# Start-up of batch 0: tensor-engine warm-up, reordered key and query projections, moved Q bank, and matching Scalar and GpSimd order

A Trainium2 kernel in raw Bass, reviewed for correctness before it was run.

## The reference

~~~python
import numpy as np
import jax
import jax.numpy as jnp
def _softmax(x, axis=-1):
    return jax.nn.softmax(x, axis=axis)
def _gelu(x):
    return jax.nn.gelu(x, approximate=True)
def _silu(x):
    return jax.nn.silu(x)
def _sigmoid(x):
    return jax.nn.sigmoid(x)
def _layernorm(x, axis=-1, eps=1e-05):
    m = jnp.mean(x, axis=axis, keepdims=True)
    v = jnp.var(x, axis=axis, keepdims=True)
    return (x - m) / jnp.sqrt(v + eps)
def _scatter_add(tgt, idx, src, axis=0):
    return tgt.at[idx].add(src)
def _segment_sum(src, seg, n):
    return jax.ops.segment_sum(src, seg, n)
kernel_name = 'mk_perceiver_d1_seqx_r2_2ac3cc'
def setup_inputs(seed: int=0):
    np.random.seed(seed)
    _w = jnp.asarray
    def _rec_inputs():
        import jax
        import jax.numpy as jnp
        _rk = jax.random.key(seed)
        x = 7.22e-05 + 1 * jax.random.normal(jax.random.fold_in(_rk, 1), (8, 64, 512), jnp.float32)
        _lenS = 64 - jax.random.randint(jax.random.fold_in(_rk, 7), (8,), 0, max(1, 64 // 4) + 1, jnp.int32)
        _lenS2 = 512 - jax.random.randint(jax.random.fold_in(_rk, 8), (8,), 0, max(1, 512 // 4) + 1, jnp.int32)
        _ctx_1024P = jax.random.normal(jax.random.fold_in(_rk, 11), (8, 16, 512), jnp.float32)
        _ctx_1024c = jax.random.dirichlet(jax.random.fold_in(_rk, 511), 0.3 * jnp.ones((16,), jnp.float32), (8, 512))
        _ctx_1024t = jnp.einsum('bsk,bkd->bsd', _ctx_1024c, _ctx_1024P)
        _ctx_1024t = _ctx_1024t * jax.lax.rsqrt(jnp.mean(jnp.square(_ctx_1024t)) + 1e-12) * 0.953939
        ctx_1024 = 4.13588e-05 + 0.999923 * (_ctx_1024t + 0.3 * jax.random.normal(jax.random.fold_in(_rk, 611), (8, 512, 512), jnp.float32))
        return (x, ctx_1024)
    x, ctx_1024 = _rec_inputs()
    def _L0_xattn_setup():
        import jax, jax.numpy as jnp
        import numpy as np
        B, S, D, H = (4, 1024, 512, 16)
        HD = D // H
        key = jax.random.key(seed)
        ks = jax.random.split(key, 11)
        s = 1.0 / np.sqrt(D)
        return {'q': jax.random.normal(ks[0], (B, S, D), jnp.float32), 'k': jax.random.normal(ks[1], (B, S, D), jnp.float32), 'v': jax.random.normal(ks[2], (B, S, D), jnp.float32), 'Wq': jax.random.normal(ks[3], (D, D), jnp.float32) * s, 'bq': jnp.zeros((D,), jnp.float32), 'Wk': jax.random.normal(ks[4], (D, D), jnp.float32) * s, 'bk': jnp.zeros((D,), jnp.float32), 'Wv': jax.random.normal(ks[5], (D, D), jnp.float32) * s, 'bv': jnp.zeros((D,), jnp.float32), 'Wo': jax.random.normal(ks[6], (D, D), jnp.float32) * s, 'bo': jnp.zeros((D,), jnp.float32)}
    _L0_xattn_all = _L0_xattn_setup()
    _L0_xattn_in = {k: v for k, v in _L0_xattn_all.items() if k in ('Wq', 'bq', 'Wk', 'bk', 'Wv', 'bv', 'Wo', 'bo')}
    del _L0_xattn_all
    def _L0_attn_setup():
        import jax, jax.numpy as jnp
        import numpy as np
        DIM = 512
        HEADS = 16
        HEAD_DIM = DIM // HEADS
        FEAT = 128
        B, N = (4, 2048)
        def _elu1(x):
            return jnp.where(x > 0, x + 1.0, jnp.exp(x))
        key = jax.random.key(seed)
        k_x, k_qkv, k_proj, k_wo, k_bo = jax.random.split(key, 5)
        x = jax.random.normal(k_x, (B, N, DIM), dtype=jnp.float32)
        w_qkv = jax.random.normal(k_qkv, (DIM, 3 * DIM), dtype=jnp.float32) * (1.0 / np.sqrt(DIM))
        proj_matrix = jax.random.normal(k_proj, (HEADS, HEAD_DIM, FEAT), dtype=jnp.float32) * (1.0 / np.sqrt(HEAD_DIM))
        w_out = jax.random.normal(k_wo, (DIM, DIM), dtype=jnp.float32) * (1.0 / np.sqrt(DIM))
        b_out = jax.random.normal(k_bo, (DIM,), dtype=jnp.float32) * 0.01
        return {'x': x, 'w_qkv': w_qkv, 'proj_matrix': proj_matrix, 'w_out': w_out, 'b_out': b_out}
    _L0_attn_all = _L0_attn_setup()
    _L0_attn_in = {k: v for k, v in _L0_attn_all.items() if k in ('w_qkv', 'proj_matrix', 'w_out', 'b_out')}
    del _L0_attn_all
    def _L0_ffn_setup():
        import jax, jax.numpy as jnp
        import numpy as np
        B, S, D = (4, 2048, 512)
        E, F_EXP = (16, 1024)
        F_C = 2.0
        F_SH = 1024
        key = jax.random.key(seed)
        ks = jax.random.split(key, 8)
        s = 0.02
        return {'hidden_states': jax.random.normal(ks[0], (B, S, D), jnp.float32), 'gate_w': jax.random.normal(ks[1], (E, D), jnp.float32) * s, 'Wg': jax.random.normal(ks[2], (E, F_EXP, D), jnp.float32) * s, 'Wu': jax.random.normal(ks[3], (E, F_EXP, D), jnp.float32) * s, 'Wd': jax.random.normal(ks[4], (E, D, F_EXP), jnp.float32) * s, 'Ws_g': jax.random.normal(ks[5], (F_SH, D), jnp.float32) * s, 'Ws_u': jax.random.normal(ks[6], (F_SH, D), jnp.float32) * s, 'Ws_d': jax.random.normal(ks[7], (D, F_SH), jnp.float32) * s}
    _L0_ffn_all = _L0_ffn_setup()
    _L0_ffn_in = {k: v for k, v in _L0_ffn_all.items() if k in ('gate_w', 'Wg', 'Wu', 'Wd', 'Ws_g', 'Ws_u', 'Ws_d')}
    del _L0_ffn_all
    return {'x': x, 'ctx_1024': ctx_1024, 'L0_xattn_Wq': _L0_xattn_in['Wq'], 'L0_xattn_bq': _L0_xattn_in['bq'], 'L0_xattn_Wk': _L0_xattn_in['Wk'], 'L0_xattn_bk': _L0_xattn_in['bk'], 'L0_xattn_Wv': _L0_xattn_in['Wv'], 'L0_xattn_bv': _L0_xattn_in['bv'], 'L0_xattn_Wo': _L0_xattn_in['Wo'], 'L0_xattn_bo': _L0_xattn_in['bo'], 'L0_attn_w_qkv': _L0_attn_in['w_qkv'], 'L0_attn_proj_matrix': _L0_attn_in['proj_matrix'], 'L0_attn_w_out': _L0_attn_in['w_out'], 'L0_attn_b_out': _L0_attn_in['b_out'], 'L0_ffn_gate_w': _L0_ffn_in['gate_w'], 'L0_ffn_Wg': _L0_ffn_in['Wg'], 'L0_ffn_Wu': _L0_ffn_in['Wu'], 'L0_ffn_Wd': _L0_ffn_in['Wd'], 'L0_ffn_Ws_g': _L0_ffn_in['Ws_g'], 'L0_ffn_Ws_u': _L0_ffn_in['Ws_u'], 'L0_ffn_Ws_d': _L0_ffn_in['Ws_d']}
def reference(x, ctx_1024, L0_xattn_Wq, L0_xattn_bq, L0_xattn_Wk, L0_xattn_bk, L0_xattn_Wv, L0_xattn_bv, L0_xattn_Wo, L0_xattn_bo, L0_attn_w_qkv, L0_attn_proj_matrix, L0_attn_w_out, L0_attn_b_out, L0_ffn_gate_w, L0_ffn_Wg, L0_ffn_Wu, L0_ffn_Wd, L0_ffn_Ws_g, L0_ffn_Ws_u, L0_ffn_Ws_d):
    import jax
    import jax.numpy as jnp
    def _L0_xattn_ref(q, k, v, Wq, bq, Wk, bk, Wv, bv, Wo, bo):
        import jax, jax.numpy as jnp
        import numpy as np
        B, S, D, H = (4, 1024, 512, 16)
        HD = D // H
        b, n, _ = q.shape
        qh = (q @ Wq + bq).reshape(b, n, H, HD)
        kh = (k @ Wk + bk).reshape(b, k.shape[1], H, HD)
        vh = (v @ Wv + bv).reshape(b, v.shape[1], H, HD)
        scale = 1.0 / np.sqrt(HD)
        scores = jnp.einsum('blhe,bshe->bhls', qh, kh)
        attn = jax.nn.softmax(scale * scores, axis=-1)
        out = jnp.einsum('bhls,bshd->blhd', attn, vh)
        out = out.reshape(b, n, H * HD)
        return out @ Wo + bo
    def _L0_attn_ref(x, w_qkv, proj_matrix, w_out, b_out):
        import jax, jax.numpy as jnp
        import numpy as np
        DIM = 512
        HEADS = 16
        HEAD_DIM = DIM // HEADS
        FEAT = 128
        B, N = (4, 2048)
        def _elu1(x):
            return jnp.where(x > 0, x + 1.0, jnp.exp(x))
        b, n, d = x.shape
        h, hd = (HEADS, HEAD_DIM)
        qkv = x @ w_qkv
        q, k, v = jnp.split(qkv, 3, axis=-1)
        to_heads = lambda t: t.reshape(b, n, h, hd).transpose(0, 2, 1, 3)
        q, k, v = (to_heads(q), to_heads(k), to_heads(v))
        q_proj = _elu1(jnp.einsum('bhnd,hdf->bhnf', q, proj_matrix))
        k_proj = _elu1(jnp.einsum('bhnd,hdf->bhnf', k, proj_matrix))
        kv = jnp.einsum('bhnf,bhnd->bhfd', k_proj, v)
        attn = jnp.einsum('bhnf,bhfd->bhnd', q_proj, kv)
        k_sum = k_proj.sum(axis=2)
        z = 1.0 / (jnp.einsum('bhnf,bhf->bhn', q_proj, k_sum) + 1e-08)
        attn = attn * z[..., None]
        out = attn.transpose(0, 2, 1, 3).reshape(b, n, d)
        return out @ w_out + b_out
    def _L0_ffn_ref(hidden_states, gate_w, Wg, Wu, Wd, Ws_g, Ws_u, Ws_d):
        import jax, jax.numpy as jnp
        import numpy as np
        B, S, D = (4, 2048, 512)
        E, F_EXP = (16, 1024)
        F_C = 2.0
        F_SH = 1024
        b, s, d = hidden_states.shape
        e = gate_w.shape[0]
        cap = int(s * F_C / e)
        logits = jnp.einsum('bsd,ed->bse', hidden_states, gate_w)
        scores = jax.nn.softmax(logits, axis=-1).transpose(0, 2, 1)
        topk_w, topk_idx = jax.lax.top_k(scores, cap)
        x_tok = jnp.take_along_axis(hidden_states[:, None, :, :], topk_idx[..., None], axis=2)
        g = jnp.einsum('becd,efd->becf', x_tok, Wg)
        u = jnp.einsum('becd,efd->becf', x_tok, Wu)
        h = jax.nn.gelu(g, approximate=False) * u
        eo = jnp.einsum('becf,edf->becd', h, Wd) * topk_w[..., None]
        offs = (jnp.arange(b) * s)[:, None, None]
        flat_idx = (topk_idx + offs).reshape(-1)
        flat = jnp.zeros((b * s, d), hidden_states.dtype)
        flat = flat.at[flat_idx].add(eo.reshape(-1, d))
        out = flat.reshape(b, s, d)
        gs = jnp.einsum('bsd,fd->bsf', hidden_states, Ws_g)
        us = jnp.einsum('bsd,fd->bsf', hidden_states, Ws_u)
        shared = jnp.einsum('bsf,df->bsd', jax.nn.gelu(gs, approximate=False) * us, Ws_d)
        return out + shared
    x = x + _L0_xattn_ref(_layernorm(x, axis=-1), ctx_1024, ctx_1024, L0_xattn_Wq, L0_xattn_bq, L0_xattn_Wk, L0_xattn_bk, L0_xattn_Wv, L0_xattn_bv, L0_xattn_Wo, L0_xattn_bo)
    x = x + _L0_attn_ref(_layernorm(x, axis=-1), L0_attn_w_qkv, L0_attn_proj_matrix, L0_attn_w_out, L0_attn_b_out)
    x = x + _L0_ffn_ref(_layernorm(x, axis=-1), L0_ffn_gate_w, L0_ffn_Wg, L0_ffn_Wu, L0_ffn_Wd, L0_ffn_Ws_g, L0_ffn_Ws_u, L0_ffn_Ws_d)
    return x
_drawn_inputs = setup_inputs
def setup_inputs(seed=0):
    import zlib
    import numpy as np
    out = dict(_drawn_inputs(seed))
    spreads = {'L0_xattn_bq': (0.0, 0.374),
     'L0_xattn_bk': (0.0, 2.0),
     'L0_xattn_bv': (0.0, 0.1),
     'L0_xattn_bo': (0.0, 0.1)}
    factors = {'L0_attn_proj_matrix': 8.0,
     'L0_attn_b_out': 7.081,
     'L0_ffn_gate_w': 4.957,
     'L0_ffn_Wg': 4.212,
     'L0_ffn_Wu': 4.054,
     'L0_ffn_Wd': 4.096,
     'L0_ffn_Ws_g': 2.765,
     'L0_ffn_Ws_u': 2.709}
    for name, (base, spread) in spreads.items():
        noise = np.random.default_rng([zlib.crc32(name.encode()), seed]).standard_normal(out[name].shape)
        drawn = base * np.exp(spread * noise) if base else spread * noise
        out[name] = jnp.asarray(drawn.astype(out[name].dtype))
    for name, factor in factors.items():
        out[name] = (out[name] * factor).astype(out[name].dtype)
    return out
~~~

## The kernel before

This version passed the check below.

Parts that the change does not touch are left out, as marked.

~~~python
from contextlib import ExitStack
import numpy as np
import concourse.bass as bass
from concourse import mybir
F32 = mybir.dt.float32
F32R = mybir.dt.float32r
U32 = mybir.dt.uint32
ALU = mybir.AluOpType
ACT = mybir.ActivationFunctionType
AX = mybir.AxisListType
P = 128
B, L, S, D = 8, 64, 512, 512
H, HD, FEAT = 16, 32, 128
E, CAP, FF = 16, 8, 1024
TOK = B * L
NT = TOK // P
KT = D // P
NS = S // P
NF = FF // P
HPT = P // HD
PAIRS = H // 2
SLOTS = B * CAP
KVW = 48
LGW = 32
EPS = 1e-5
BANK = 512
def perceiver_block(nc, x_d, ctx_d, wq_d, bq_d, wk_d, bk_d, wv_d, bv_d, wo_d, bo_d, wqkv_d, proj_d,
                    wout_d, bout_d, gate_d, wg_d, wu_d, wd_d, wsg_d, wsu_d, wsd_d, out_d):
    main = ExitStack()
    with main:
        def sb(stack, name, shape, dt=F32):
            return stack.enter_context(nc.sbuf_tensor(name, shape, dt))
        def sem(name):
            return main.enter_context(nc.semaphore(name))
# ... lines 35 to 130 left out
        QKV_ORDER = (4, 5, 6, 0, 1, 2, 3, 7, 8, 9, 10, 11)
        QKV_AT = {n: i + 1 for i, n in enumerate(QKV_ORDER)}
# ... lines 133 to 220 left out
        ps = main.enter_context(nc.psum_tensor("ps", [P, 8, BANK], F32))
# ... lines 222 to 253 left out
        kv_ps, kv_done, att_ps, att_done = sem("kv_ps"), [sem("kv_done_act"), sem("kv_done_dve")], sem("att_ps"), sem("att_done")
        attT_ps, attT_done = sem("attT_ps"), sem("attT_done")
        logit_ps, lsub_done, lexp_done, score_done = (
            sem("logit_ps"), sem("lsub_done"), sem("lexp_done"), sem("score_done"))
        scoreT_ps, spread_done, pick_ps, pick_done = (
            sem("scoreT_ps"), sem("spread_done"), sem("pick_ps"), sem("pick_done"))
        slot_ps, slot_done = sem("slot_ps"), [sem("slot_done_act"), sem("slot_done_dve")]
        logitT_ps, logitT_done = sem("logitT_ps"), sem("logitT_done")
        xr_hi_done, xr_split = sem("xr_hi_done"), sem("xr_split")
        give_ps, give_done, last_T_done = sem("give_ps"), sem("give_done"), sem("last_T_done")
        last_done = [sem("last_done_act"), sem("last_done_dve")]
        g_ps, u_ps, gelu_done, hid_done = sem("g_ps"), sem("u_ps"), sem("gelu_done"), sem("hid_done")
        hidT_ps, hidT_done, down_ps, half_done, eo_done = (
            sem("hidT_ps"), sem("hidT_done"), sem("down_ps"), sem("half_done"), sem("eo_done"))
        eo_sent = [sem(f"eo_sent{i}") for i in range(2)]
        sx_done = sem("sx_done")
        y_ps, y_done, out_sent = sem("y_ps"), sem("y_done"), sem("out_sent")
        PROJ, TRANS, AV = (0, 1), ((2, 3), (5, 6)), 4
        SCORE = (5, 6, 7, 2, 5, 6, 7, 3)
        GROUP = PAIRS // 2
        FIRST_K = 4
        Q_BANK = (3, 4, 0, 1)
        LN_BANK, RES_BANK = 2, ((7, 0, 1, 7), (0, 1, 2, 3))
        ROW_BANK = 4
        LOGIT_T_BANK, LOGIT_BANK, GATHER_BANK = 2, 3, (2, 3, 6, 7)
        BY_DVE = (5, 7)
        ATT_BANK = (7, 2, 3, 5)
        LIN_ORDER = [("p", 8, 0), ("k", 0, 0), ("k", 0, 1), ("p", 9, 0), ("k", 0, 2), ("k", 0, 3), ("p", 10, 0), ("p", 11, 0)]
        for ahead, behind in ((("k", 1), ("kv", 0)), (("k", 2), ("kv", 1)), (("k", 3), ("kv", 2)),
                              (("q", 0), ("kv", 3))):
            for r in range(4):
                LIN_ORDER += [(*ahead, r), (*behind, r)]
        LIN_ORDER += [("q", 1, r) for r in range(4)]
        def act_relus(u):
            return u % 2 == 0 or u >= NT * KT
        for t in range(NT):
            LIN_ORDER += [("q", 2 + t // 2, 2 * t % 4), ("q", 2 + t // 2, 2 * t % 4 + 1), ("att", 0, t)]
        LIN_ORDER += [("att", 1, 0), ("att", 1, 1), ("T", 0, 0), ("att", 1, 2), ("T", 0, 1), ("att", 1, 3), ("T", 0, 2)]
        QKV_BY = [("dve",)] * 4 + [("act", "dve")] * 4 + [("dve",)] * 4
        SHARED = [("s", i) for i in range(NF)]
        ITEMS, REST = SHARED[:1], SHARED[1:]
        for e in range(E):
            ITEMS.append(("e", e))
            if REST and e % 2:
                ITEMS.append(REST.pop(0))
        AT = {item: n for n, item in enumerate(ITEMS)}
        LAST = len(ITEMS) - 1
        def side(n):
            return (n if n < LAST else n - 1) % 2
        Y_BANK = [n for n in range(8) if n not in (2 * side(LAST), 2 * side(LAST) + 1, 4 + side(LAST), 6 + side(LAST))]
        LAST_SHARED = LAST - 2
# ... lines 305 to 317 left out
        LATE = E - 3
        STRIPES = (B - 1, *range(B - 1))
# ... lines 320 to 336 left out
        def _(sp):
# ... lines 338 to 343 left out
            sp.dma_start(x[:], x_d.rearrange("(t p) d -> p t d", p=P)).then_inc(x_in, 16)
            sp.dma_start(wq_raw[:], wq_d).then_inc(wq_in, 16)
            sp.dma_start(bo_rows[:], bo_d.partition_broadcast(P)).then_inc(rows_in, 16)
            with sp.Fori(1, B) as b:
                sp.wait_ge(ctx_split, b + KT - 1)
                sp.dma_start(ctx_raw[:], ctx_d[b]).then_inc(ctx_in, 16)
            sp.dma_start(w_o[:], wo_d).then_inc(wo_in, 16)
# ... lines 351 to 367 left out
            def expert_load(kind, e):
                tiles, src, arrived, used = {"g": (w_g, wg_d, wg_in, g_ps), "u": (w_u, wu_d, wu_in, u_ps),
                                             "d": (w_d, wd_d, wd_in, down_ps)}[kind]
                if e >= 2:
                    n = AT["e", e - 2]
                    sp.wait_ge(used, downs_upto(n) if kind == "d" else n + 1)
                sp.dma_start(tiles[e % 2][:], src[e]).then_inc(arrived[e % 2], 16)
            expert_load("g", 1)
            expert_load("u", 1)
# ... lines 377 to 389 left out
                sp.wait_ge(y_done, t + 1)
                sp.dma_start(out_d[P * t:P * (t + 1), :], x[:, t, :]).then_inc(out_sent, 16)
            sp.wait_ge(out_sent, 16 * NT)
        @block.gpsimd
        def _(pool):
            pool.memset(ident[:], 0.0).then_inc(consts, 1)
            pool.memset(ones[:].bitcast(F32), 1.0).then_inc(consts, 1)
            pool.memset(head_mask[:], 0.0).then_inc(consts, 1)
            pool.iota(iota_p[:], [[0, 1]], base=0, channel_multiplier=1,
                      allow_small_or_imprecise_dtypes=True).then_inc(consts, 1)
            pool.wait_ge(consts, 4)
            for hh in range(HPT):
                pool.memset(head_mask[HD * hh:HD * (hh + 1), hh % 2:hh % 2 + 1], 1.0).then_inc(consts, 1)
            pool.wait_ge(consts, 4 + HPT)
            pool.affine_select(out=ident[:], in_=ident[:], compare_op=ALU.not_equal, fill=1.0, base=0,
                               pattern=[[-1, P]], channel_multiplier=1).then_inc(consts, 1)
            def add_row_bias(i, row_bias):
                pool.wait_ge(xn_done, NT * (i + 1))
                for t in range(NT):
                    pool.tensor_tensor(x[:, t, :], x[:, t, :], row_bias[:], ALU.add).then_inc(xbias_done, 1)
            pool.wait_ge(rows_in, 16)
            add_row_bias(0, bo_rows)
            def weights_low(parts):
                for i in parts:
                    raw, hi, lo = qkv_weights(i)
                    pool.wait_ge(qkv_hi_done, i + 1)
                    pool.tensor_tensor(lo, raw, hi.bitcast(F32), ALU.subtract).then_inc(qkv_lo_done, 1)
            pool.wait_ge(v_ps, B * NS)
            pool.memset(v_bd[:], 0.0).then_inc(vbd_zero, 1)
            pool.wait_ge(vbd_zero, 1)
            for par in range(2):
                rows = slice(L * par, L * (par + 1))
                pool.memset(v_bd[rows, :, :, par, HD:HD + 1], 1.0).then_inc(vbd_zero, 1)
            pool.wait_ge(vbd_zero, 3)
            weights_low(range(12))
            pool.wait_ge(rows_in, 32)
            pool.wait_ge(proj_split, 2)
            add_row_bias(1, bout_rows)
            pool.wait_ge(res_ps, 2 * NT)
            pool.tensor_copy(expert_of[:], ident[0:E, 0:E].unsqueeze(2).to_broadcast([E, E, CAP])).then_inc(expert_map, 1)
            pool.wait_ge(slot_ps, 2 * KT)
            pool.memset(give_last_T[:], 0.0).then_inc(last_T_zero, 1)
        @block.scalar
        def _(act):
            def ln_std(k, tiles=range(NT)):
                for t in tiles:
                    act.wait_ge(stats_done, NT * k + t + 1)
                    act.activation(std[:, t:t + 1], var_eps[:, t:t + 1], ACT.Sqrt).then_inc(std_done, 1)
            def xn_high_tile(t):
                toks = slice(P * t, P * (t + 1))
                act.wait_ge(xnT_ps, 2 * KT + t + 1)
                act.copy(xn_hi[:, :, toks], bank(ROW_BANK + t).rearrange("p (k c) -> p k c", k=KT)).then_inc(xn_hi_done, 1)
            def rows_high(tiles):
                for t in tiles:
                    act.wait_ge(xn_done, 2 * NT + t + 1)
                    act.copy(xr_hi[t], xn_moe[:, t, :]).then_inc(xr_hi_done, 1)
            def xn_high():
                for dt in range(KT):
                    act.wait_ge(xnT_ps, dt + 1)
                    act.copy(xn_hi[:, dt, :], bank(LN_BANK + dt)).then_inc(xn_hi_done, 1)
            def xn_high_linear(t):
                act.wait_ge(xnT_ps, KT + t + 1)
                act.copy(xn_hi[:, :, P * t:P * (t + 1)], bank(t).rearrange("p (k c) -> p k c", k=KT)).then_inc(xn_hi_done, 1)
            def ctx_high(b, par):
                act.wait_ge(ctx_in, b * 16)
                act.copy(ctx_hi[:, par], ctx_raw[:]).then_inc(ctx_hi_done, 1)
            def first_high():
                for dt in range(KT):
                    act.wait_ge(wk_in[dt], 16)
                    act.copy(wk_hi[:, dt], wk_raw[:, dt]).then_inc(w_hi, 1)
                    act.wait_ge(ctx0_in[dt], 16)
                    act.copy(ctx_hi[:, 0, dt], ctx_raw[:, dt]).then_inc(ctx_hi_done, 1)
            def v_out(b, st):
                act.wait_ge(v_ps, b * NS + st + 1)
                act.copy(v_s[:, st, :], bank(PROJ[st % 2])).then_inc(v_done, 1)
            def k_out(b, ht, first=False):
                act.wait_ge(k_ps, b * KT + ht + 1)
                act.activation(k_T[:, ht, :], bank(FIRST_K + ht if first else PROJ[ht % 2]), ACT.Identity,
                               bias=bias_k[:, ht:ht + 1], scale=1.0).then_inc(k_done, 1)
            def q_out(ht):
                act.wait_ge(q_ps, ht + 1)
                act.activation(q_T[:, ht, :], bank(Q_BANK[ht]), ACT.Identity,
                               bias=bias_q_scaled[:, ht:ht + 1], scale=HD ** -0.5).then_inc(q_done, 1)
            def probs_T_out(b, tiles=range(KT)):
                for ht in tiles:
                    act.wait_ge(pT_ps, b * PAIRS + 2 * ht + 1)
                    act.copy(probs_T[:, ht % 2, 0].rearrange("p s c -> p (s c)"), bank(TRANS[ht % 2][0])).then_inc(pT_done[0], 1)
            def exponent(b, p):
                act.wait_ge(max_done, b * PAIRS + p + 1)
                act.activation(probs[:, p, :], bank(SCORE[p]), ACT.Exp, bias=neg_max[:, p:p + 1], scale=1.0,
                               accum_out=row_sum[:, p:p + 1]).then_inc(exp_done, 1)
            def values_and_exponents(b):
                for g in range(2):
                    for i in range(GROUP):
                        exponent(b, GROUP * g + i)
                        if i >= 2:
                            v_out(b, 2 * g + i - 2)
            first_high()
            act.wait_ge(wv_in, 16)
            for dt in range(KT):
                act.copy(wv_hi[:, dt], wv_raw[:, dt]).then_inc(w_hi, 1)
            act.wait_ge(bias_in, 48)
            ln_std(0, (0, 1))
            act.wait_ge(wq_in, 16)
            for dt in range(KT):
                act.copy(wq_hi[:, dt], wq_raw[:, dt]).then_inc(w_hi, 1)
            for ht in range(KT):
                k_out(0, ht, first=True)
            ln_std(0, (2, 3))
            act.wait_ge(wv_split, KT)
            for st in range(NS - 1):
                v_out(0, st)
            xn_high()
            v_out(0, NS - 1)
            ctx_high(1, 1)
            act.wait_ge(bias_scaled, 1)
            q_out(0)
            for p in range(GROUP - 1):
                exponent(0, p)
            q_out(2)
            for p in range(GROUP - 1, PAIRS):
                exponent(0, p)
            def step(b, par, more=True):
                if more:
                    ctx_high(b + 1, 1 - par)
                k_out(b, 0)
                k_out(b, 1)
                k_out(b, 2)
                probs_T_out(b - 1, (0, 1))
                k_out(b, 3)
                probs_T_out(b - 1, (2, 3))
                values_and_exponents(b)
            with act.Fori(1, B - 1, 2) as b:
                step(b, 1)
                step(b + 1, 0)
            step(B - 1, 1, more=False)
            def last_probs_T_out(ht):
                for pr in range(2):
                    act.wait_ge(pT_ps, (B - 1) * PAIRS + 2 * ht + pr + 1)
                    act.copy(probs_T[:, ht % 2, pr].rearrange("p s c -> p (s c)"), bank(TRANS[ht % 2][pr])).then_inc(pT_done[0], 1)
            def qkv_high(parts):
                for i in parts:
                    raw, hi, lo = qkv_weights(i)
                    act.copy(hi, raw).then_inc(qkv_hi_done, 1)
            def heads_high(n, halves, ht):
                act.wait_ge(qkv_ps, QKV_AT[n])
                for pr in range(2):
                    rows = slice(64 * pr, 64 * (pr + 1))
                    act.copy(halves[rows, ht, pr, :], ps[rows, qkv_bank(n), :]).then_inc(high_done, 1)
            def values_out(n):
                act.wait_ge(qkv_ps, QKV_AT[n])
# ... lines 541 to 589 left out
            def shared_high_gu(i):
                if i:
                    act.wait_ge(g_ps, AT["s", i - 1] + 1)
                    act.wait_ge(u_ps, AT["s", i - 1] + 1)
                act.copy(ws_g_hi[:], ws_g[:, g_stripe(i)]).then_inc(ws_hi_done, 1)
                act.copy(ws_u_hi[:], ws_u[:, i]).then_inc(ws_hi_done, 1)
            def shared_high_d(i):
                if i:
                    act.wait_ge(down_ps, downs_upto(AT["s", i - 1]))
                act.copy(ws_d_hi[:], ws_d[:, i, :]).then_inc(ws_hi_done, 1)
            act.wait_ge(gate_in, 16)
            act.copy(gate_hi[:], gate[:]).then_inc(gate_hi_done, 1)
            act.wait_ge(wsg_in, 16)
            act.wait_ge(wsu_in, 16)
# ... lines 604 to 614 left out
            act.wait_ge(logit_ps, 1)
            act.copy(logit_T, ps[0:E, LOGIT_T_BANK, :]).then_inc(logitT_done, 1)
            act.wait_ge(lsub_done, 1)
            act.activation(logit[:], logit[:], ACT.Exp).then_inc(lexp_done, 1)
# ... lines 619 to 631 left out
            def half_out(n):
                e = ITEMS[n][1]
                act.wait_ge(down_ps, downs_upto(n) - (NT // 2 if n == LAST - 1 else 0))
                mine, other = eo_rows(e)
                act.copy(eo_of(e)[mine, :], ps[other, 6 + side(n), :]).then_inc(half_done, 1)
            def item_out(n):
                if is_expert(n):
                    act.wait_ge(hidT_ps, experts_upto(n))
                    act.copy(hid_T[:, side(n)].rearrange("p j c -> p (j c)"), bank(4 + side(n))).then_inc(hidT_done, 1)
                else:
                    act.wait_ge(hid_done, n + 1)
                    act.copy(hid_hi[:, side(n), :], hid[:, side(n), :]).then_inc(hid_hi_done, 1)
                if 1 < n < LAST:
                    send(n)
                if n == LAST:
                    act.wait_ge(down_ps, downs_upto(n))
                    act.copy(hid[0:64, side(n), :], ps[0:64, 6 + side(n), :]).then_inc(last_done[0], 1)
                elif is_expert(n) and n < LAST - 1:
                    half_out(n)
            item_gelu(0)
            for g in range(2 * KT):
                if g not in BY_DVE:
                    act.wait_ge(slot_ps, g + 1)
                    act.copy(slots_of(g), gathered(g)).then_inc(slot_done[0], 1)
            act.wait_ge(slot_ps, 2 * KT)
            item_out(0)
# ... lines 658 to 675 left out
        def _(dve):
# ... lines 677 to 681 left out
            def ln_stats(t):
                link(dve.bn_stats(stats[:, t, :], x[:, t, :]))
                link(dve.bn_aggr(mean_var[:, t, :], stats[:, t, :]))
                dve.tensor_scalar(var_eps[:, t:t + 1], mean_var[:, t, 1:2], EPS, None, ALU.add).then_inc(stats_done, 1)
            def ln_rows(k, t, xn):
                r, v, w = rstd[:, t:t + 1], var_eps[:, t:t + 1], newton[:, t:t + 1]
# ... lines 688 to 701 left out
            def xn_low_tile(t):
                toks = slice(P * t, P * (t + 1))
                dve.wait_ge(xn_hi_done, 2 * KT + t + 1)
                dve.tensor_tensor(xn_lo_moe[:, :, toks], bank(ROW_BANK + t).rearrange("p (k c) -> p k c", k=KT),
                                  xn_hi[:, :, toks].bitcast(F32), ALU.subtract).then_inc(xn_split, 1)
            def xn_low():
                for dt in range(KT):
                    dve.wait_ge(xn_hi_done, dt + 1)
                    dve.tensor_tensor(xn_lo_cross[:, dt, :], bank(LN_BANK + dt), xn_hi[:, dt, :].bitcast(F32),
                                      ALU.subtract).then_inc(xn_split, 1)
            def xn_low_linear(t):
                toks = slice(P * t, P * (t + 1))
                dve.wait_ge(xn_hi_done, KT + t + 1)
                dve.tensor_tensor(xn_lo[:, :, toks], bank(t).rearrange("p (k c) -> p k c", k=KT),
                                  xn_hi[:, :, toks].bitcast(F32), ALU.subtract).then_inc(xn_split, 1)
            def ctx_low(b, par):
                dve.wait_ge(ctx_hi_done, b + KT)
                dve.tensor_tensor(ctx_lo[:, par], ctx_raw[:], ctx_hi[:, par].bitcast(F32),
                                  ALU.subtract).then_inc(ctx_split, 1)
            def w_low(n, lo, raw, hi):
                dve.wait_ge(w_hi, n)
                dve.tensor_tensor(lo, raw, hi.bitcast(F32), ALU.subtract).then_inc(w_split, 1)
            def first_low():
                for dt in range(KT):
                    w_low(dt + 1, wk_lo[:, dt], wk_raw[:, dt], wk_hi[:, dt])
                    dve.wait_ge(ctx_hi_done, dt + 1)
                    dve.tensor_tensor(ctx_lo[:, 0, dt], ctx_raw[:, dt], ctx_hi[:, 0, dt].bitcast(F32),
                                      ALU.subtract).then_inc(ctx_split, 1)
            def q_out(ht):
                dve.wait_ge(q_ps, ht + 1)
                dve.tensor_scalar(q_T[:, ht, :], bank(Q_BANK[ht]), bias_q[:, ht:ht + 1], HD ** -0.5,
                                  ALU.add, ALU.mult).then_inc(q_done, 1)
            def probs_T_out(b, tiles=range(KT)):
                for ht in tiles:
                    dve.wait_ge(pT_ps, b * PAIRS + 2 * ht + 2)
                    dve.tensor_copy(probs_T[:, ht % 2, 1].rearrange("p s c -> p (s c)"), bank(TRANS[ht % 2][1])).then_inc(pT_done[1], 1)
            def o_out(b):
# ... lines 739 to 742 left out
            def normalise(b, p):
                dve.wait_ge(exp_done, b * PAIRS + p + 1)
                dve.reciprocal(row_inv[:, p:p + 1], row_sum[:, p:p + 1]).then_inc(inv_done, 1)
                dve.wait_ge(inv_done, b * PAIRS + p + 1)
                dve.tensor_scalar(probs[:, p, :], probs[:, p, :], row_inv[:, p:p + 1], None,
                                  ALU.mult).then_inc(prob_done, 1)
# ... lines 749 to 893 left out
            for t in range(1, NT):
                xn_low_tile(t)
            def rows_low(tiles):
                for t in tiles:
                    dve.wait_ge(xr_hi_done, t + 1)
# ... lines 899 to 907 left out
            def hidden_low(n):
                dve.wait_ge(hid_hi_done, shared_before(n) + 1)
                dve.tensor_tensor(hid_lo[:, side(n), :], hid[:, side(n), :], hid_hi[:, side(n), :].bitcast(F32),
                                  ALU.subtract).then_inc(hid_split, 1)
            def item_sum(n, tiles=range(NT)):
                kind, i = ITEMS[n][:2]
                if kind == "s":
                    if shared_before(n):
                        dve.wait_ge(sx_done, NT * shared_before(n) + tiles[0])
                    for t in tiles:
                        dve.wait_ge(down_ps, downs_upto(n) - NT + t + 1 + (n == LAST_SHARED and t >= NT // 2))
                        dve.tensor_tensor(x[:, t, :], bank(shared_down_bank(n, t)), x[:, t, :], ALU.add).then_inc(sx_done, 1)
                elif n == LAST:
# ... lines 921 to 945 left out
            own = ident[0:E, 0:E].unsqueeze(2).to_broadcast([E, E, SLOTS])
            def spread(src, dst, slots=slice(0, SLOTS)):
                flat = src[:].rearrange("e b c -> e (b c)")[:, slots].unsqueeze(1).to_broadcast([E, E, slots.stop - slots.start])
                dve.tensor_tensor(dst[0:E, :, slots], flat, own[:, :, slots], ALU.mult).then_inc(spread_done, 1)
            for i in range(2):
                spread(top_f, spread_i, slice(SLOTS // 2 * i, SLOTS // 2 * (i + 1)))
# ... lines 952 to 979 left out
            for i in range(2):
                for par in range(2):
# ... lines 982 to 984 left out
                    weight = weight_T[:, 4 * i:4 * (i + 1)].rearrange("p (t v) -> p t v", v=2)[:, :, par]
                    dve.tensor_tensor(dst, src, weight.unsqueeze(2).to_broadcast([P, 2, L]), ALU.mult).then_inc(give_done, 1)
            item_sum(1)
            shared_low_d(1)
# ... lines 989 to 1007 left out
            item_sum(LAST)
            dve.wait_ge(sx_done, NT * len(SHARED))
            for t in range(NT):
                dve.wait_ge(y_ps, t + 1)
                dve.tensor_tensor(x[:, t, :], bank(Y_BANK[t]), x[:, t, :], ALU.add).then_inc(y_done, 1)
        @block.tensor
        def _(pe):
            def ln_transpose():
                for t in range(NT):
                    pe.wait_ge(xn_done, t + 1)
                    for dt in range(KT):
                        ins = pe.transpose(ps[:, LN_BANK + dt, P * t:P * (t + 1)], xn_cross[:, t, P * dt:P * (dt + 1)],
                                           ident[:])
                        if t == NT - 1:
                            ins.then_inc(xnT_ps, 1)
            def linear_transpose(t):
                pe.wait_ge(xn_done, NT + t + 1)
                pe.wait_ge(x_done, min(t + 2, NT - 1))
                for dt in range(KT):
                    ins = pe.transpose(ps[:, t, P * dt:P * (dt + 1)], xn_lin[:, t, P * dt:P * (dt + 1)], ident[:])
                ins.then_inc(xnT_ps, 1)
            def product3(dst, lhs, rhs):
                (l_hi, l_lo), (r_hi, r_lo) = lhs, rhs
                for dt in range(KT):
                    for i, (a, c) in enumerate(((l_hi, r_hi), (l_hi, r_lo), (l_lo, r_hi))):
                        ins = pe.matmul(dst, a(dt), c(dt), start=(dt == 0 and i == 0), stop=(dt == KT - 1 and i == 2))
                return ins
            def first_keys():
                for dt in range(KT):
                    pe.wait_ge(w_split, dt + 1)
                    pe.wait_ge(ctx_split, dt + 1)
                    for ht in range(KT):
                        cols = slice(P * ht, P * (ht + 1))
                        for i, (w, c) in enumerate(((wk_hi, ctx_hi), (wk_hi, ctx_lo), (wk_lo, ctx_hi))):
                            ins = pe.matmul(bank(FIRST_K + ht), w[:, dt, cols], c[:, 0, dt, :],
                                            start=(dt == 0 and i == 0), stop=(dt == KT - 1 and i == 2))
                        if dt == KT - 1:
                            ins.then_inc(k_ps, 1)
            def project_k(b, par, tiles=range(KT)):
                pe.wait_ge(ctx_split, b + KT)
                for ht in tiles:
                    if ht >= 2:
                        pe.wait_ge(k_done, b * KT + ht - 1)
                    else:
                        pe.wait_ge(v_done, b * NS + ht - 1)
                    cols = slice(P * ht, P * (ht + 1))
                    product3(bank(PROJ[ht % 2]),
                             (lambda dt: wk_hi[:, dt, cols], lambda dt: wk_lo[:, dt, cols]),
                             (lambda dt: ctx_hi[:, par, dt, :], lambda dt: ctx_lo[:, par, dt, :])).then_inc(k_ps, 1)
            def project_v(b, par, st, first=False):
                if st >= 2:
                    pe.wait_ge(v_done, b * NS + st - 1)
                elif first:
                    pe.wait_ge(wv_split, KT)
                else:
                    pe.wait_ge(k_done, b * KT + st + 3)
                cols = slice(P * st, P * (st + 1))
                product3(bank(PROJ[st % 2]),
                         (lambda dt: ctx_hi[:, par, dt, cols], lambda dt: ctx_lo[:, par, dt, cols]),
                         (lambda dt: wv_hi[:, dt, :], lambda dt: wv_lo[:, dt, :])).then_inc(v_ps, 1)
            def score_group(b, g):
                for t in range(2):
                    ht = 2 * g + t
                    for j in range(HPT):
                        rows, side = slice(HD * j, HD * (j + 1)), (j + t) % 2
                        ins = pe.matmul(ps[L * side:L * (side + 1), SCORE[2 * ht + j // 2], :],
                                        q_T[rows, ht, L * b:L * (b + 1)], k_T[rows, ht, :], start=True, stop=True)
                ins.then_inc(score_ps, 1)
            def values_and_scores(b, par):
                for g in range(2):
                    pe.wait_ge(k_done, b * KT + 2 * g + 2)
                    if g == 0:
                        pe.wait_ge(exp_done, b * PAIRS)
                    else:
                        pe.wait_ge(exp_done, b * PAIRS + GROUP - 1)
                    score_group(b, g)
                    for st in range(2 * g, 2 * g + 2):
                        project_v(b, par, st)
            def probs_transpose(b, ht):
                if ht == 0:
                    pe.wait_ge(exp_done, b * PAIRS + PAIRS)
                for pr in range(2):
                    pe.wait_ge(prob_done, b * PAIRS + 2 * ht + pr + 1)
                    if ht >= 2:
                        pe.wait_ge(*rows_copied(b, ht - 2, pr))
                    for st in range(NS):
                        ins = pe.transpose(ps[:, TRANS[ht % 2][pr], P * st:P * (st + 1)],
                                           probs[:, 2 * ht + pr, P * st:P * (st + 1)], ident[:])
                    ins.then_inc(pT_ps, 1)
            def attend(b, ht):
                for pr in range(2):
                    pe.wait_ge(*rows_copied(b, ht, pr))
                for st in range(NS):
                    for j in range(HPT):
                        pr, side = j // 2, (j + ht) % 2
                        cols = slice(P * ht + HD * j, P * ht + HD * (j + 1))
                        ins = pe.matmul(ps[HD * j:HD * (j + 1), AV, L * ht:L * (ht + 1)], v_s[:, st, cols],
                                        probs_T[:, ht % 2, pr, st, L * side:L * (side + 1)],
                                        start=(st == 0), stop=(st == NS - 1), skip_group_check=True)
                ins.then_inc(o_ps, 1)
            def attention(b):
                pe.wait_ge(v_done, b * NS + NS)
                attend(b, 0)
                attend(b, 1)
                probs_transpose(b, 2)
                probs_transpose(b, 3)
                attend(b, 2)
                attend(b, 3)
            pe.wait_ge(consts, HPT + 5)
            first_keys()
            for st in range(NS - 1):
                project_v(0, 0, st, first=True)
            pe.wait_ge(k_done, 2)
            ln_transpose()
            project_v(0, 0, NS - 1, first=True)
            def project_q(ht):
                cols = slice(P * ht, P * (ht + 1))
                for dt in range(KT):
                    if ht == 0:
                        pe.wait_ge(wq_split, dt + 1)
                        pe.wait_ge(xn_split, dt + 1)
                    for i, (w, c) in enumerate(((wq_hi, xn_hi), (wq_hi, xn_lo_cross), (wq_lo, xn_hi))):
                        ins = pe.matmul(bank(Q_BANK[ht]), w[:, dt, cols], c[:, dt, :],
                                        start=(dt == 0 and i == 0), stop=(dt == KT - 1 and i == 2))
                ins.then_inc(q_ps, 1)
            pe.wait_ge(xn_split, 2)
            project_q(0)
            project_q(1)
            pe.wait_ge(k_done, KT)
            pe.wait_ge(q_done, 2)
            score_group(0, 0)
            pe.wait_ge(v_done, NS)
            project_q(2)
            project_q(3)
            pe.wait_ge(q_done, KT)
            pe.wait_ge(exp_done, GROUP - 1)
            score_group(0, 1)
            def step(b, par):
                project_k(b, par, range(KT - 1))
                probs_transpose(b - 1, 0)
                probs_transpose(b - 1, 1)
                project_k(b, par, (KT - 1,))
                attention(b - 1)
                values_and_scores(b, par)
            for b in range(1, B):
                step(b, b % 2)
            def residual(k, t, rows_T, w, behind=None):
                for dt in range(KT):
                    if behind and dt == KT // 2:
                        behind()
                    ins = pe.matmul(bank(RES_BANK[k][t]), rows_T[:, dt, P * t:P * (t + 1)], w[:, dt, :],
                                    start=(dt == 0), stop=(dt == KT - 1))
                ins.then_inc(res_ps, 1)
            def cross_residual(t):
                pe.wait_ge(o_done, 2 * (t + 1))
                residual(0, t, o_T, w_o)
            pe.wait_ge(wo_in, 16)
            pe.wait_ge(exp_done, B * PAIRS)
            cross_residual(0)
            pe.wait_ge(v_done, B * NS)
            cross_residual(1)
            probs_transpose(B - 1, 0)
# ... lines 1170 to 1186 left out
            def qkv_project(n):
                if n >= 8:
                    qkv_out(n - 4)
                pe.wait_ge(qkv_lo_done, 4 if 4 <= n < 8 else KT + n + 1 if n < 4 else n + 1)
                pe.wait_ge(xn_split, KT + n - 3 if 4 <= n < 8 else KT + NT)
                if n == 4:
                    pe.wait_ge(o_done, B)
# ... lines 1194 to 1306 left out
            def item_transpose(n):
# ... lines 1308 to 1312 left out
                ins.then_inc(hidT_ps, 1)
            def item_down(n, tiles=range(NT)):
                if is_expert(n):
                    pe.wait_ge(hidT_done, experts_upto(n))
# ... lines 1317 to 1351 left out
            pe.wait_ge(gate_split, 1)
            pe.wait_ge(xn_hi_done, 2 * KT + NT - 1)
            logits(((gate_hi, xn_hi), (gate_lo, xn_hi)), ahead, True, False)
            pe.wait_ge(ws_split, 1)
            first_gate((("hi", xn_hi),), ahead, True, False)
            moe_transpose(NT - 1)
            first_gate((("lo", xn_hi),), ahead, False, False)
            pe.wait_ge(xn_split, 2 * KT + NT - 1)
            logits(((gate_hi, xn_lo_moe),), ahead, False, True)
            pe.wait_ge(xn_hi_done, 2 * KT + NT)
            logits(((gate_hi, xn_hi), (gate_lo, xn_hi)), last, True, False)
            pe.wait_ge(xn_split, 2 * KT + NT)
            logits(((gate_hi, xn_lo_moe),), last, False, True).then_inc(logit_ps, 1)
            first_gate((("hi", xn_lo_moe),), ahead, False, True)
            pe.wait_ge(logitT_done, 1)
            for t in range(NT):
                ins = pe.transpose(ps[:, LOGIT_BANK, E * t:E * (t + 1)], logit_T[:, P * t:P * (t + 1)], ident[0:E, 0:E])
            ins.then_inc(logitT_ps, 1)
            first_gate((("hi", xn_hi), ("lo", xn_hi), ("hi", xn_lo_moe)), last, True, True).then_inc(g_ps, 1)
            pe.wait_ge(score_done, 1)
            for t in range(NT):
# ... lines 1373 to 1375 left out
            for i in range(2):
                pe.wait_ge(spread_done, i + 1)
                pe.matmul(bank(4 + i), ones[0:E, :], spread_i[0:E, :, SLOTS // 2 * i:SLOTS // 2 * (i + 1)],
                          start=True, stop=True).then_inc(pick_ps, 1)
            for g in range(2 * KT):
                dt, pair = g % KT, g // KT
# ... lines 1382 to 1457 left out
def kernel(**inputs):
# ... lines 1459 to 1487 left out
    args = [nc.dram_tensor(f"in_{k}", v.shape, mybir.dt.from_np(v.dtype), kind="ExternalInput").ap() for k, v in arrays.items()]
    out = nc.dram_tensor("out", (TOK, D), F32, kind="ExternalOutput").ap()
# ... lines 1490 to 1493 left out
~~~

## The change

The change shortens the start of the kernel. Warm-up matmuls on `ones` raise the tensor engine's clock, a dummy Sqrt brings in the activation table early, and the first key and query products are reordered so that the terms built only from high parts run before the low parts exist. The layer-norm transposes go inside the last value projection. Query tile 2 and the first key tile of batch 1 are pulled ahead to fill tensor-engine gaps, and the bias add on GpSimd waits until the start-up is over.

~~~diff
--- before.py
+++ after.py
@@ -271,9 +271,10 @@
         PROJ, TRANS, AV = (0, 1), ((2, 3), (5, 6)), 4
         SCORE = (5, 6, 7, 2, 5, 6, 7, 3)
         GROUP = PAIRS // 2
         FIRST_K = 4
-        Q_BANK = (3, 4, 0, 1)
+        Q_BANK = (6, 4, 0, 1)
+        WARM = 32
         LN_BANK, RES_BANK = 2, ((7, 0, 1, 7), (0, 1, 2, 3))
         ROW_BANK = 4
         LOGIT_T_BANK, LOGIT_BANK, GATHER_BANK = 2, 3, (2, 3, 6, 7)
         BY_DVE = (5, 7)
@@ -407,8 +408,9 @@
                 pool.wait_ge(xn_done, NT * (i + 1))
                 for t in range(NT):
                     pool.tensor_tensor(x[:, t, :], x[:, t, :], row_bias[:], ALU.add).then_inc(xbias_done, 1)
             pool.wait_ge(rows_in, 16)
+            pool.wait_ge(score_ps, 4)
             add_row_bias(0, bo_rows)
             def weights_low(parts):
                 for i in parts:
                     raw, hi, lo = qkv_weights(i)
@@ -483,32 +485,36 @@
                     for i in range(GROUP):
                         exponent(b, GROUP * g + i)
                         if i >= 2:
                             v_out(b, 2 * g + i - 2)
+            def query_weights_high(tiles):
+                act.wait_ge(wq_in, 16)
+                for dt in tiles:
+                    act.copy(wq_hi[:, dt], wq_raw[:, dt]).then_inc(w_hi, 1)
+            act.wait_ge(consts, 4)
+            act.activation(newton[:, 0:1], iota_p[:], ACT.Sqrt)
             first_high()
             act.wait_ge(wv_in, 16)
             for dt in range(KT):
                 act.copy(wv_hi[:, dt], wv_raw[:, dt]).then_inc(w_hi, 1)
             act.wait_ge(bias_in, 48)
-            ln_std(0, (0, 1))
-            act.wait_ge(wq_in, 16)
-            for dt in range(KT):
-                act.copy(wq_hi[:, dt], wq_raw[:, dt]).then_inc(w_hi, 1)
             for ht in range(KT):
                 k_out(0, ht, first=True)
+            ln_std(0, (0, 1))
+            query_weights_high((0, 1))
+            act.wait_ge(wv_split, KT)
+            v_out(0, 0)
+            query_weights_high((2, 3))
             ln_std(0, (2, 3))
-            act.wait_ge(wv_split, KT)
-            for st in range(NS - 1):
-                v_out(0, st)
+            v_out(0, 1)
+            v_out(0, 2)
             xn_high()
             v_out(0, NS - 1)
             ctx_high(1, 1)
             act.wait_ge(bias_scaled, 1)
             q_out(0)
-            for p in range(GROUP - 1):
-                exponent(0, p)
             q_out(2)
-            for p in range(GROUP - 1, PAIRS):
+            for p in range(PAIRS):
                 exponent(0, p)
             def step(b, par, more=True):
                 if more:
                     ctx_high(b + 1, 1 - par)
@@ -1025,25 +1031,26 @@
                 pe.wait_ge(x_done, min(t + 2, NT - 1))
                 for dt in range(KT):
                     ins = pe.transpose(ps[:, t, P * dt:P * (dt + 1)], xn_lin[:, t, P * dt:P * (dt + 1)], ident[:])
                 ins.then_inc(xnT_ps, 1)
-            def product3(dst, lhs, rhs):
+            def product3(dst, lhs, rhs, behind=None):
                 (l_hi, l_lo), (r_hi, r_lo) = lhs, rhs
                 for dt in range(KT):
+                    if behind and dt == KT // 2:
+                        behind()
                     for i, (a, c) in enumerate(((l_hi, r_hi), (l_hi, r_lo), (l_lo, r_hi))):
                         ins = pe.matmul(dst, a(dt), c(dt), start=(dt == 0 and i == 0), stop=(dt == KT - 1 and i == 2))
                 return ins
             def first_keys():
                 for dt in range(KT):
-                    pe.wait_ge(w_split, dt + 1)
-                    pe.wait_ge(ctx_split, dt + 1)
-                    for ht in range(KT):
-                        cols = slice(P * ht, P * (ht + 1))
-                        for i, (w, c) in enumerate(((wk_hi, ctx_hi), (wk_hi, ctx_lo), (wk_lo, ctx_hi))):
+                    for i, (w, c) in enumerate(((wk_hi, ctx_hi), (wk_lo, ctx_hi), (wk_hi, ctx_lo))):
+                        pe.wait_ge(*((ctx_hi_done, dt + 1), (w_split, dt + 1), (ctx_split, dt + 1))[i])
+                        for ht in range(KT):
+                            cols = slice(P * ht, P * (ht + 1))
                             ins = pe.matmul(bank(FIRST_K + ht), w[:, dt, cols], c[:, 0, dt, :],
                                             start=(dt == 0 and i == 0), stop=(dt == KT - 1 and i == 2))
-                        if dt == KT - 1:
-                            ins.then_inc(k_ps, 1)
+                            if dt == KT - 1 and i == 2:
+                                ins.then_inc(k_ps, 1)
             def project_k(b, par, tiles=range(KT)):
                 pe.wait_ge(ctx_split, b + KT)
                 for ht in tiles:
                     if ht >= 2:
@@ -1053,9 +1060,9 @@
                     cols = slice(P * ht, P * (ht + 1))
                     product3(bank(PROJ[ht % 2]),
                              (lambda dt: wk_hi[:, dt, cols], lambda dt: wk_lo[:, dt, cols]),
                              (lambda dt: ctx_hi[:, par, dt, :], lambda dt: ctx_lo[:, par, dt, :])).then_inc(k_ps, 1)
-            def project_v(b, par, st, first=False):
+            def project_v(b, par, st, first=False, behind=None):
                 if st >= 2:
                     pe.wait_ge(v_done, b * NS + st - 1)
                 elif first:
                     pe.wait_ge(wv_split, KT)
@@ -1063,9 +1070,9 @@
                     pe.wait_ge(k_done, b * KT + st + 3)
                 cols = slice(P * st, P * (st + 1))
                 product3(bank(PROJ[st % 2]),
                          (lambda dt: ctx_hi[:, par, dt, cols], lambda dt: ctx_lo[:, par, dt, cols]),
-                         (lambda dt: wv_hi[:, dt, :], lambda dt: wv_lo[:, dt, :])).then_inc(v_ps, 1)
+                         (lambda dt: wv_hi[:, dt, :], lambda dt: wv_lo[:, dt, :]), behind).then_inc(v_ps, 1)
             def score_group(b, g):
                 for t in range(2):
                     ht = 2 * g + t
                     for j in range(HPT):
@@ -1112,39 +1119,41 @@
                 probs_transpose(b, 2)
                 probs_transpose(b, 3)
                 attend(b, 2)
                 attend(b, 3)
+            pe.wait_ge(consts, 4)
+            for _ in range(WARM):
+                pe.matmul(ps[:, LN_BANK, 0:P], ones[:], ones[:], start=True, stop=True)
             pe.wait_ge(consts, HPT + 5)
             first_keys()
             for st in range(NS - 1):
                 project_v(0, 0, st, first=True)
             pe.wait_ge(k_done, 2)
-            ln_transpose()
-            project_v(0, 0, NS - 1, first=True)
+            project_v(0, 0, NS - 1, first=True, behind=ln_transpose)
             def project_q(ht):
                 cols = slice(P * ht, P * (ht + 1))
-                for dt in range(KT):
-                    if ht == 0:
-                        pe.wait_ge(wq_split, dt + 1)
-                        pe.wait_ge(xn_split, dt + 1)
-                    for i, (w, c) in enumerate(((wq_hi, xn_hi), (wq_hi, xn_lo_cross), (wq_lo, xn_hi))):
+                for i, (w, c) in enumerate(((wq_hi, xn_hi), (wq_lo, xn_hi), (wq_hi, xn_lo_cross))):
+                    for dt in range(KT):
+                        if ht == 0:
+                            pe.wait_ge(*((xn_hi_done, dt + 1), (wq_split, dt + 1), (xn_split, dt + 1))[i])
                         ins = pe.matmul(bank(Q_BANK[ht]), w[:, dt, cols], c[:, dt, :],
                                         start=(dt == 0 and i == 0), stop=(dt == KT - 1 and i == 2))
                 ins.then_inc(q_ps, 1)
-            pe.wait_ge(xn_split, 2)
+            pe.wait_ge(k_done, KT)
             project_q(0)
             project_q(1)
-            pe.wait_ge(k_done, KT)
+            pe.wait_ge(v_done, NS)
+            project_q(2)
             pe.wait_ge(q_done, 2)
             score_group(0, 0)
-            pe.wait_ge(v_done, NS)
-            project_q(2)
+            pe.wait_ge(q_done, 3)
             project_q(3)
+            project_k(1, 1, (0,))
             pe.wait_ge(q_done, KT)
             pe.wait_ge(exp_done, GROUP - 1)
             score_group(0, 1)
             def step(b, par):
-                project_k(b, par, range(KT - 1))
+                project_k(b, par, range(b == 1, KT - 1))
                 probs_transpose(b - 1, 0)
                 probs_transpose(b - 1, 1)
                 project_k(b, par, (KT - 1,))
                 attention(b - 1)
~~~

## The check

The check is the build for the chip, then a run in the instruction-level simulator with its race detector on. The run must end, and the outputs must be finite and agree with the reference within bounds. The ways it can end:

A. it passes
B. a data race: two accesses to the same memory (SBUF, PSUM or DRAM) that nothing orders, a PSUM bank conflict among them
C. a semaphore race: a wait that different increments can meet, or an increment or clear that is not ordered with a wait and can change what the wait sees
D. deadlock or hang: instructions wait on each other for ever, whether the build finds the cycle, the simulator stops, or the run times out
E. NaN or inf turns up in an output or on the way
F. wrong values: finite, but they differ from the reference by more than the check allows
G. a read of memory that was never written or still holds another tile's data, or an access out of bounds
H. the build refuses the kernel: no space, an operand or instruction that the hardware rules do not allow, or a check of the builder such as low-precision accumulation
I. the chip stops the program with an error

## The review, before the run

**`q_done`, the riskiest place.** Two engines increment this semaphore. Scalar runs `q_out(0)` and `q_out(2)`; by the counts, Vector supplies tiles 1 and 3.

- Before the change, the tensor engine issued `project_q(0)` and `project_q(1)`, then `pe.wait_ge(q_done, 2)`. Only tiles 0 and 1 could have been counted, so 2 meant both.
- Now the order is `project_q(0)`, `project_q(1)`, `pe.wait_ge(v_done, NS)`, `project_q(2)`, `pe.wait_ge(q_done, 2)`, `score_group(0, 0)`.
- When that wait stands, `q_ps` can reach 3. Scalar runs `q_out(0)` and `q_out(2)` back to back, since the exponents now follow both. Those two increments give 2 without Vector's tile 1.
- `score_group(0, 0)` reads `q_T[rows, ht, ...]` for ht = 0 and 1, and tile 1 is the one not guaranteed.
- No other visible edge covers it. `v_done` and `k_done` come from Scalar. `bias_scaled` concerns the scaled bias that Scalar's `q_out` reads and should be raised earlier.

In real timing Vector probably finishes first, so the values may be right, but the wait can be met by {0,1} or {0,2}. Elsewhere the kernel keeps one semaphore per engine for such cases (`pT_done[0]`/`[1]`, `kv_done`, `slot_done`, `last_done`). `pe.wait_ge(q_done, 3)` and `pe.wait_ge(q_done, KT)` are sound, because exactly 3 and 4 projections have been issued by then.

**PSUM banks.**
- Bank 6 (new `Q_BANK[0]`) held key tile 2. `pe.wait_ge(k_done, KT)` precedes `project_q(0)`. The next writer is `score_group(0, 0)`. Any two of the counted increments include `q_out(0)`, so bank 6 is free.
- Bank 4 is written by `project_q(1)`. `project_q(0)` has already waited for `xn_split` 4, so the layer-norm readers are done.
- Banks 5 and 2 for the scores are covered by the same wait.
- Bank 0: `project_q(2)` follows `v_done` 4, and `project_k(1, 1, (0,))` follows `q_done` 3. Bank 1 for key tile 1 follows `q_done` 4.
- Warm-up writes bank 2 only, from the tensor engine, and nothing reads it before the transposes overwrite it.
- `ln_transpose` inside an open group in bank 1 writes banks 2 to 5. The zero regions are disjoint, and `residual(..., behind)` already nests work this way.

**Accumulation.** `first_keys` starts each bank at dt=0, i=0 and stops at dt=3, i=2, with four `k_ps` increments. `project_q` starts and stops once per tile. All three terms are still summed.

**High parts without their own wait.** `wk_hi[dt]` is copied before `ctx_hi[dt]`, and all of `wq_hi` before `xn_high`, both on Scalar. `ctx_hi_done` and `xn_hi_done` therefore cover them through in-order completion, which waits such as `k_done >= 2` already rely on.

**Dummy Sqrt.** `consts` 4 means the first four GpSimd instructions are done, so `ones` and `iota_p` are ready, because later GpSimd increments wait for 4. The inputs are 0 to 127, so the result is finite. Vector's first write of `newton` should follow `std_done`, which Scalar raises later.

**Deadlock.**
- Scalar needs `wv_split` before it copies `wq_hi` 2 and 3. This is safe if Vector splits Wv before Wq, as the `w_hi` order suggests.
- `project_k(1, 1, (0,))` needs `ctx_split` 5 before `score_group(0, 1)`. This is safe if Vector's `ctx_low(1, 1)` precedes its second group of maxima. That Vector code is not shown, so some risk remains.
- GpSimd's `score_ps` 4 is reached in batch 1, and nothing visible before that needs its bias add.
- `range(b == 1, KT - 1)` gives tiles 1 and 2 for batch 1 and 0 to 2 afterwards. No tile is projected twice or skipped.

Least trust: `pe.wait_ge(q_done, 2)` placed after `project_q(2)`.

A 0.13, B 0.10, C 0.67, D 0.06, E 0.005, F 0.015, G 0.01, H 0.01, I 0.00

Forecast: C.

## The result

The version failed with a semaphore race.

~~~text
SemaphoreRace: Activation (I-348) increments semaphore 153:q_done from 2 to 3 and is not ordered after PE (I-2491)'s wait for it >= 2, which can be met by DVE (I-1242) (incremented it to 2) and also by this update: on hardware the wait may pass after either.
~~~

## The repair

A later version passed the same check. Against the failing version:

~~~diff
--- before.py
+++ after.py
@@ -231,19 +231,19 @@
         gate_hi_done, gate_split = sem("gate_hi_done"), sem("gate_split")
         wsg_in, wsu_in, wsd_in = sem("wsg_in"), sem("wsu_in"), sem("wsd_in")
         consts, expert_map, last_T_zero = sem("consts"), sem("expert_map"), sem("last_T_zero")
         chain = sem("dve_chain")
         stats_done, std_done, xn_done = sem("stats_done"), sem("std_done"), sem("xn_done")
         xnT_ps = sem("xnT_ps")
         w_hi, w_split, wv_split, wq_split = sem("w_hi"), sem("w_split"), sem("wv_split"), sem("wq_split")
         ctx_hi_done, ctx_split = sem("ctx_hi_done"), sem("ctx_split")
         k_ps, k_done, v_ps, v_done = sem("k_ps"), sem("k_done"), sem("v_ps"), sem("v_done")
-        q_ps, q_done, bias_scaled = sem("q_ps"), sem("q_done"), sem("bias_scaled")
+        q_ps, q_done, bias_scaled = sem("q_ps"), [sem("q_done_act"), sem("q_done_dve")], sem("bias_scaled")
         score_ps, max_done, exp_done, inv_done, prob_done = (
             sem("score_ps"), sem("max_done"), sem("exp_done"), sem("inv_done"), sem("prob_done"))
         pT_ps = sem("pT_ps")
         pT_done = [sem("pT_done_act"), sem("pT_done_dve")]
         o_ps, o_done = sem("o_ps"), sem("o_done")
         xbias_done, res_ps, x_done = sem("xbias_done"), sem("res_ps"), sem("x_done")
         qkv_hi_done, qkv_lo_done = sem("qkv_hi_done"), sem("qkv_lo_done")
         xn_hi_done, xn_split = sem("xn_hi_done"), sem("xn_split")
         qkv_ps, high_done, qkv_act, qkv_dve = sem("qkv_ps"), sem("high_done"), sem("qkv_act"), sem("qkv_dve")
@@ -465,19 +465,19 @@
                 act.wait_ge(v_ps, b * NS + st + 1)
                 act.copy(v_s[:, st, :], bank(PROJ[st % 2])).then_inc(v_done, 1)
             def k_out(b, ht, first=False):
                 act.wait_ge(k_ps, b * KT + ht + 1)
                 act.activation(k_T[:, ht, :], bank(FIRST_K + ht if first else PROJ[ht % 2]), ACT.Identity,
                                bias=bias_k[:, ht:ht + 1], scale=1.0).then_inc(k_done, 1)
             def q_out(ht):
                 act.wait_ge(q_ps, ht + 1)
                 act.activation(q_T[:, ht, :], bank(Q_BANK[ht]), ACT.Identity,
-                               bias=bias_q_scaled[:, ht:ht + 1], scale=HD ** -0.5).then_inc(q_done, 1)
+                               bias=bias_q_scaled[:, ht:ht + 1], scale=HD ** -0.5).then_inc(q_done[0], 1)
             def probs_T_out(b, tiles=range(KT)):
                 for ht in tiles:
                     act.wait_ge(pT_ps, b * PAIRS + 2 * ht + 1)
                     act.copy(probs_T[:, ht % 2, 0].rearrange("p s c -> p (s c)"), bank(TRANS[ht % 2][0])).then_inc(pT_done[0], 1)
             def exponent(b, p):
                 act.wait_ge(max_done, b * PAIRS + p + 1)
                 act.activation(probs[:, p, :], bank(SCORE[p]), ACT.Exp, bias=neg_max[:, p:p + 1], scale=1.0,
                                accum_out=row_sum[:, p:p + 1]).then_inc(exp_done, 1)
             def values_and_exponents(b):
@@ -730,19 +730,19 @@
             def first_low():
                 for dt in range(KT):
                     w_low(dt + 1, wk_lo[:, dt], wk_raw[:, dt], wk_hi[:, dt])
                     dve.wait_ge(ctx_hi_done, dt + 1)
                     dve.tensor_tensor(ctx_lo[:, 0, dt], ctx_raw[:, dt], ctx_hi[:, 0, dt].bitcast(F32),
                                       ALU.subtract).then_inc(ctx_split, 1)
             def q_out(ht):
                 dve.wait_ge(q_ps, ht + 1)
                 dve.tensor_scalar(q_T[:, ht, :], bank(Q_BANK[ht]), bias_q[:, ht:ht + 1], HD ** -0.5,
-                                  ALU.add, ALU.mult).then_inc(q_done, 1)
+                                  ALU.add, ALU.mult).then_inc(q_done[1], 1)
             def probs_T_out(b, tiles=range(KT)):
                 for ht in tiles:
                     dve.wait_ge(pT_ps, b * PAIRS + 2 * ht + 2)
                     dve.tensor_copy(probs_T[:, ht % 2, 1].rearrange("p s c -> p (s c)"), bank(TRANS[ht % 2][1])).then_inc(pT_done[1], 1)
             def o_out(b):
                 dve.wait_ge(o_ps, b * KT + KT)
                 dve.tensor_tensor(o_T[:, :, bass.ds(b * L, L)],
                                   bank(AV)[:, 0:KT * L].rearrange("p (t l) -> p t l", l=L),
                                   bias_v[:].unsqueeze(2).to_broadcast([P, KT, L]), ALU.add).then_inc(o_done, 1)
@@ -1137,24 +1137,25 @@
                             pe.wait_ge(*((xn_hi_done, dt + 1), (wq_split, dt + 1), (xn_split, dt + 1))[i])
                         ins = pe.matmul(bank(Q_BANK[ht]), w[:, dt, cols], c[:, dt, :],
                                         start=(dt == 0 and i == 0), stop=(dt == KT - 1 and i == 2))
                 ins.then_inc(q_ps, 1)
             pe.wait_ge(k_done, KT)
             project_q(0)
             project_q(1)
             pe.wait_ge(v_done, NS)
             project_q(2)
-            pe.wait_ge(q_done, 2)
+            for done in q_done:
+                pe.wait_ge(done, 1)
             score_group(0, 0)
-            pe.wait_ge(q_done, 3)
+            pe.wait_ge(q_done[0], 2)
             project_q(3)
             project_k(1, 1, (0,))
-            pe.wait_ge(q_done, KT)
+            pe.wait_ge(q_done[1], 2)
             pe.wait_ge(exp_done, GROUP - 1)
             score_group(0, 1)
             def step(b, par):
                 project_k(b, par, range(b == 1, KT - 1))
                 probs_transpose(b - 1, 0)
                 probs_transpose(b - 1, 1)
                 project_k(b, par, (KT - 1,))
                 attention(b - 1)
                 values_and_scores(b, par)
~~~

## Why

**The fault.** Two engines increment `q_done`. `q_out` on Scalar (the tool's Activation) ends in `.then_inc(q_done, 1)` and runs for tiles 0 and 2. `q_out` on Vector (the tool's DVE) ends the same way. Its calls stand in omitted lines, but the repair waits for two increments from each engine and passes, so Vector has tiles 1 and 3.

Before the change the tensor engine issued `project_q(0)` and `project_q(1)`, then stood at `pe.wait_ge(q_done, 2)`, and only afterwards issued `project_q(2)`. Scalar's `q_out(2)` begins with `act.wait_ge(q_ps, ht + 1)`, that is `q_ps` 3, which only `project_q(2)` can bring about. Tile 2's increment was therefore ordered after the wait, and a count of 2 could only mean tiles 0 and 1.

The change moves `project_q(2)` in front of that wait:

- `project_q(0)`, `project_q(1)`
- `pe.wait_ge(v_done, NS)`
- `project_q(2)`
- `pe.wait_ge(q_done, 2)`
- `score_group(0, 0)`

Now `q_ps` can be 3 while the wait stands, and up to three increments may arrive. Scalar also runs `q_out(0)` and `q_out(2)` back to back, because the exponents between them were moved behind both. The count reaches 2 either from tiles 0 and 1 or from tiles 0 and 2.

**The message.** Tile 3 is projected only after `pe.wait_ge(q_done, 3)`, so the first three increments belong to tiles 0, 1 and 2. The tool says Vector raised the count to 2, so that was tile 1. The increment before it was Scalar's tile 0, and Scalar's step from 2 to 3 is tile 2. In the simulated run the wait was thus met by the intended pair. The checker objects because tile 2's increment could equally have met it, and nothing orders it after the wait.

`score_group(0, 0)` reads `q_T[rows, ht, L * b:L * (b + 1)]` for ht = 0 and 1. Under the other order, tile 1 has no guarantee.

**The repair.** The cure has three parts.

- `q_done` becomes `[sem("q_done_act"), sem("q_done_dve")]`, and each `q_out` increments its own entry.
- `for done in q_done: pe.wait_ge(done, 1)` asks for one increment from each engine. Scalar issues tile 0 before tile 2, and Vector's first tile is 1, so the two waits name tiles 0 and 1 exactly. Tile 2 can no longer stand in for tile 1.
- The later waits are carried over. `q_done[0]` at 2 adds tile 2, whose bank 0 is then free for `project_k(1, 1, (0,))`. `q_done[1]` at 2 adds tile 3.

This is a real cure, since the missing order on tile 1 now exists. The old waits for 3 and for `KT` were sound on one semaphore, because exactly 3 and 4 projections had been issued when they stood. They change only because the semaphore was split. Every line of the repair serves this fault.

The early `project_q(2)` stays in place, so the overlap the change sought is kept. Two smaller cures would be to wait for 3 before `score_group(0, 0)`, or to put `project_q(2)` back behind the wait. Both are not run.

**What is not settled.** No run shows Vector finishing tile 1 after Scalar finishes tile 2, so how likely that is remains unknown. The other parts of the change (the warm-up, the early Sqrt, the reordered products, the moved bank, the GpSimd wait) are unchanged in the version that passed.

## On a chip

It could do harm: if Vector were late with tile 1, `score_group(0, 0)` would read that tile of `q_T` before it is written, and the scores of heads 4 to 7 for batch 0 would be wrong with no error raised by the wait. This rests on the code and on the Trainium skill's page "Trainium Architecture — The Big Picture", which says the engines run separate instruction streams ordered only by semaphores. No chip run is shown, and in the simulator Vector's increment for tile 1 came before Scalar's for tile 2.

## The review in hindsight

The review was right, in its letter and in the place. The deciding step was to list which projections had been issued when the wait stands: "When that wait stands, `q_ps` can reach 3." From there it found that Scalar's two increments "give 2 without Vector's tile 1". It also noticed that the exponents no longer lie between Scalar's two `q_out` calls, and that other semaphores in this kernel are already split by engine, which is the form the repair took.

It inferred from the counts that Vector handles tiles 1 and 3, and the repair's waits bear that out. It passed the waits for 3 and `KT` by the same counting. Its deadlock suspicion about `project_k(1, 1, (0,))` depended on omitted Vector code. The repaired version keeps that call and passes.

One small gap: the bank list leaves out bank 7, which the first scores also write. It is safe, because `pe.wait_ge(k_done, KT)` covers key tile 3, which sat there.

## What to carry to other kernels

When work is moved ahead of a wait on a semaphore that several engines increment, list again which increments can have arrived by the time the wait stands. If more can arrive than the wait counts, the number may no longer say which producers are done. For compute instructions, check whether the increments of one semaphore come in order from one engine, or whether the wait counts everything that can have arrived. An issuing engine's DMAs do not complete in order, so a semaphore per engine does not name them. The Trainium skill's page "DMA: Bandwidth & Descriptors" reports the same arithmetic, observed on trn2 in one test program, where a later DMA's completions filled an earlier one's count on a shared semaphore; it asks for one semaphore per in-flight slot.
